# A change to a kernel

A Trainium2 kernel in raw Bass for eight cores. Each change is traced through the code before it is run; then its result is given, and at the end why.

## The inputs

From the reference program:

~~~python
kernel_name = 'mk_seq_preln_d1_jaxref_1024_e4e988'
~~~

The reference program's inputs, by name, type and shape, before any split over the cores:

~~~text
L0_attn_x: float32 [8, 2048, 1024]
L0_attn_Wq: float32 [1024, 1024]
L0_attn_bq: float32 [1024]
L0_attn_Wk: float32 [1024, 1024]
L0_attn_bk: float32 [1024]
L0_attn_Wv: float32 [1024, 1024]
L0_attn_bv: float32 [1024]
L0_attn_Wo: float32 [1024, 1024]
L0_attn_bo: float32 [1024]
L0_attn_g1: float32 [1024]
L0_attn_be1: float32 [1024]
L0_attn_W1: float32 [1024, 4096]
L0_attn_b1: float32 [4096]
L0_attn_W2: float32 [4096, 1024]
L0_attn_b2: float32 [1024]
L0_attn_g2: float32 [1024]
L0_attn_be2: float32 [1024]
L0_ffn_fast_b: float32 [16, 16]
L0_ffn_w_fc: float32 [4096, 1024]
L0_ffn_w_proj: float32 [1024, 4096]
L0_ffn_u: float32 [4096, 16]
L0_ffn_v: float32 [16, 1024]
L0_ffn_gate: float32 []
~~~

## The kernel

This version passes the check below. Parts that the changes do not touch are left out, as marked.

~~~python
import contextlib
import numpy as np
import concourse.bass as bass
import concourse.mybir as mybir
from concourse.bass_utils import run_bass_kernel_spmd
F32 = mybir.dt.float32
BF16 = mybir.dt.bfloat16
AF = mybir.ActivationFunctionType
ALU = mybir.AluOpType
AX = mybir.AxisListType
S, D, FF, NH, HD = 2048, 1024, 4096, 16, 64
ND, NF, NT = D // 128, FF // 128, S // 128
# ... lines 13 to 18 left out
SLABS = []
for _s in range(NT):
    SLABS += [("w1", 2 * _s, _s), ("w1", 2 * _s + 1, _s)]
    if 1 <= _s <= ND:
        SLABS.append(("wq", _s - 1, _s))
N_LOOP1 = len(SLABS)
for _s in range(2 * NT):
    SLABS.append(("w2", _s, NT + _s))
WQ_LAST = max(n for n, sl in enumerate(SLABS) if sl[0] == "wq")
def slab_buf(n):
    return n % 2 if n < N_LOOP1 else 0
def slab_turn(n):
    return sum(1 for m in range(n + 1) if slab_buf(m) == slab_buf(n))
def out_index(n):
    return sum(1 for sl in SLABS[:n] if sl[0] != "wq")
STAGES = []
for _kind, _g in [("W1", 0), ("W2", 0), ("W1", 1), ("W2", 1), ("FC", 0), ("PJ", 0),
                  ("W1", 2), ("W2", 2), ("FC", 1), ("PJ", 1), ("W1", 3), ("W2", 3),
                  ("FC", 2), ("PJ", 2), ("FC", 3), ("PJ", 3)]:
    if _kind in ("W1", "FC"):
        STAGES.append((_kind, _g, 0, NF))
    else:
        for _h in range(2):
            STAGES.append((_kind, _g, _h, 16 if _kind == "W2" else 8))
RING0 = [sum(st[3] for st in STAGES[:k]) for k in range(len(STAGES) + 1)]
MAIN0 = [NF * sum(1 for st in STAGES[:k] if st[0] in ("W1", "FC")) for k in range(len(STAGES) + 1)]
HALF0 = [4 * sum(1 for st in STAGES[:k] if st[0] in ("W2", "PJ")) for k in range(len(STAGES) + 1)]
# ... lines 46 to 56 stand in the diff
    def __init__(self, eng, sem):
        self.eng, self.sem, self.n = eng, sem, 0
    def after(self, ins):
        ins.then_inc(self.sem, 1)
        self.n += 1
        self.eng.wait_ge(self.sem, self.n)
# ... lines 63 to 66 left out
    def need(self, n):
        self.eng.wait_ge(self.sem, n)
def build_program():
    nc = bass.Bass("TRN2", target_bir_lowering=False)
    def ext(name, shape):
        return nc.dram_tensor(name, shape, F32, kind="ExternalInput").ap()
# ... lines 73 to 86 left out
    w1s_d = nc.dram_tensor("w1s", [NF, 128, 2048], BF16).ap()
    w2s_d = nc.dram_tensor("w2s", [2, NF // 2, 128, 2, 2, 512], BF16).ap()
    fcs_d = nc.dram_tensor("fcs", [NF, 128, 1152], BF16).ap()
    pjs_d = nc.dram_tensor("pjs", [2, NF // 4, 128, 4, 512], BF16).ap()
    a_d = nc.dram_tensor("a_res", [S, D], F32).ap()
    x1_d = nc.dram_tensor("x1_res", [S, D], F32).ap()
# ... lines 93 to 95 left out
    with contextlib.ExitStack() as ctx:
        en = ctx.enter_context
        def sem(name):
            return en(nc.semaphore(name))
        T_t = en(nc.sbuf_tensor("T", [128, 16384], F32))
        H_t = en(nc.sbuf_tensor("H", [128, 16384], F32))
        R_t = en(nc.sbuf_tensor("R", [128, 19456], F32))
# ... lines 103 to 115 left out
        veps, rs = col[:, 263:264], col[:, 264:265]
        negone, gate_c, fsum, nthr = col[:, 265:266], col[:, 266:267], col[:, 268:272], col[:, 272:273]
        fadd = col[:, 273:274]
        bnh = col[:, 274:298]
# ... lines 120 to 125 stand in the diff
            return ps[:, b * 512:(b + 1) * 512]
        def bankb(b):
            return psb[:, b * 1024:(b + 1) * 1024]
        def R(o, n=1024):
# ... lines 130 to 140 left out
        ZHL = Rb(13312)
        QHL = [Rb(13312), Rb(18432)]
# ... lines 143 to 160 left out
        ZH = [Rb(8192 + 512 * t, 512) for t in range(4)]
        ZL = [Rb(10240 + 512 * t, 512) for t in range(4)]
# ... lines 163 to 175 left out
        ws_in = [sem("ws_in0"), sem("ws_in1")]
        ws_hi, ws_split = sem("ws_hi"), sem("ws_split")
        wo_out = [sem("wo_out0"), sem("wo_out1")]
        consts, idb_ok, vfb_mm, vfb_ok = sem("consts"), sem("idb_ok"), sem("vfb_mm"), sem("vfb_ok")
# ... lines 180 to 185 stand in the diff
            sem("kq_rn"), sem("kq_n"))
        q_hi, q_lo, bq_in, bq_ok = sem("q_hi"), sem("q_lo"), sem("bq_in"), sem("bq_ok")
        wof_in, m_mm, m_hi, m_lo = sem("wof_in"), sem("m_mm"), sem("m_hi"), sem("m_lo")
        ps_in, ps_abs = [sem("ps_in0"), sem("ps_in1")], sem("ps_abs")
        xo_in, xo_b, orow_in = [sem("xo_in0"), sem("xo_in1")], sem("xo_b"), sem("orow_in")
        o_mm, p_ev, a_var, a_rs, a_ok, a_hi, a_lo = (
            sem("o_mm"), sem("p_ev"), sem("a_var"), sem("a_rs"), sem("a_ok"), sem("a_hi"),
            sem("a_lo"))
        a_out = [sem("a_out0"), sem("a_out1")]
        ring_in = [sem(f"ring_in{j}") for j in range(NR)]
        pe_step, tmp_ok, hp, half_ev = sem("pe_step"), sem("tmp_ok"), sem("hp"), sem("half_ev")
# ... lines 197 to 206 left out
        y_out = [sem(f"y_out{j}") for j in range(3)]
        l_x_in, x1_out = [sem("l_x_in0"), sem("l_x_in1")], [sem("x1_out0"), sem("x1_out1")]
        l_xb, l_v1, l_rs1, l_x1, l_v2, l_rs2, l_z, l_zh, l_zl = (
            sem("l_xb"), sem("l_v1"), sem("l_rs1"), sem("l_x1"), sem("l_v2"), sem("l_rs2"),
# ... lines 211 to 216 stand in the diff
                w1_part = min(done, NF // 2)
                eng.wait_ge(wo_out[b], 16 * w1_part + 32 * (done - w1_part))
        def wait_all_slabs(eng):
            for b in range(2):
                eng.wait_ge(wo_out[b], 16 * (NF // 2) + 32 * (NF // 2))
        PIECES = []
        for k, (kind, g, h, _) in enumerate(STAGES):
            if kind in ("W2", "PJ"):
                PIECES += [(kind, g, h, t) for t in range(4)]
        def y_stores_before(q, b):
            return sum(1 for j in range(q) if j % 3 == b and PIECES[j][0] == "PJ")
        def prog_sync(sy):
            def load_x(s):
                sy.dma_start(out=XS, in_=x_d[s * 128:(s + 1) * 128, :]).then_inc(x_in, 16)
            def load_slab(n):
                kind, i, _ = SLABS[n]
                if kind == "w1":
                    src = w1t_d[i].rearrange("p k f -> p (k f)")
                elif kind == "wq":
                    src = wq_d[i * 128:(i + 1) * 128, :]
                else:
                    src = w2_d[i * 128:(i + 1) * 128, :]
                sy.dma_start(out=WST[slab_buf(n)], in_=src).then_inc(ws_in[slab_buf(n)], 16)
            def store_slab(n):
                kind, i, _ = SLABS[n]
                o = out_index(n)
                sy.wait_ge(ws_split, n + 1)
                if kind == "w1":
                    sy.dma_start(out=w1s_d[i], in_=WOUT[o % 2]).then_inc(wo_out[o % 2], 16)
                elif kind == "w2":
                    w3 = WOUT[o % 2].rearrange("p (l c) -> p l c", l=2)
                    for h in range(2):
# ... lines 249 to 262 stand in the diff
                    sy.wait_ge(pw_split, m - 3)
                w = wv_d if m < ND else wk_d
                sy.dma_start(out=PST[m % 4], in_=w[(m % ND) * 128:(m % ND + 1) * 128, :]
                             ).then_inc(pw_in[m % 4], 16)
                if m == 5:
                    sy.dma_start(out=BV, in_=row("bv")).then_inc(bias_in, 16)
                    sy.dma_start(out=BK, in_=row("bk")).then_inc(bias_in, 16)
# ... lines 270 to 285 stand in the diff
            for k in range(ND):
                sy.dma_start(out=Wo[:, k * 1024:(k + 1) * 1024],
                             in_=wo_d[k * 128:(k + 1) * 128, :]).then_inc(wof_in, 16)
            def load_pj_stats(m):
# ... lines 290 to 293 left out
                             in_=wpj_d[j * 128:(j + 1) * 128, q * 512:(q + 1) * 512]
                             ).then_inc(ps_in[m % 2], 16)
            sy.wait_ge(kv_mm, NT)
            load_pj_stats(0)
# ... lines 298 to 303 stand in the diff
                if s == 12:
                    sy.wait_ge(m_mm, 2 * ND)
# ... lines 306 to 311 stand in the diff
            for k, (kind, g, h, ns) in enumerate(STAGES):
                for i in range(ns):
                    ring_src.append((kind, h, i))
            def load_ring(n):
                kind, h, i = ring_src[n]
                b = n % NR
                if kind == "W1":
                    src, dst = w1s_d[i], RINGb[b]
                elif kind == "W2":
                    src, dst = w2s_d[h, i].rearrange("p a l c -> p (a l c)"), RINGb[b]
                elif kind == "FC":
                    src, dst = fcs_d[i], RINGb[b][:, 0:1152]
                else:
                    src, dst = pjs_d[h, i].rearrange("p a c -> p (a c)"), RINGb[b]
                sy.dma_start(out=dst, in_=src).then_inc(ring_in[b], 16)
            sy.wait_ge(kq_mm, 4 * NT)
            sy.dma_start(out=G2, in_=row("g2")).then_inc(frow_in, 16)
# ... lines 329 to 339 stand in the diff
                                 in_=thr_pj, allow_slow_non_contiguous=True).then_inc(scr_out, 16)
                if s == 6:
                    sy.wait_ge(scr_out, 16)
                    sy.dma_start(out=SCROW, in_=scr_d.unsqueeze(0).partition_broadcast(128)
# ... lines 344 to 364 left out
            def store_pj(m):
                sy.wait_ge(pj_ot, m + 1)
                j, q = m // 4, m % 4
                for e in range(2):
                    sy.dma_start(out=pjs_d[j // 4, 2 * q + e, :, :,
# ... lines 370 to 377 stand in the diff
                    n = RING0[k] + i
                    if n + NR < RING0[-1]:
                        nk = ring_src[n + NR][0]
                        if nk == "W2" and n + NR == RING0[1]:
# ... lines 382 to 389 left out
                        sy.wait_ge(pe_step, n + 1)
                        load_ring(n + NR)
                    if k == 0:
                        if i + 2 < NF:
# ... lines 394 to 400 stand in the diff
                            store_fc(i - 1)
                    if k in (1, 2):
                        m = i if k == 1 else 16 + i
                        if m == 0:
# ... lines 405 to 407 left out
                                         in_=u_d.rearrange("(i p) r -> i p r", p=128)
                                         .transpose([1, 0, 2])).then_inc(u_in, 16)
                        if m + 2 < 32:
# ... lines 411 to 416 stand in the diff
                        if i % 4 == 3:
                            qd = i // 4
                            sy.wait_ge(u_ev, qd + 1)
# ... lines 420 to 423 left out
        def prog_pe(t):
            def transposes(j, src, b_hi=4, b_lo=5):
                hi, lo = src
                if j:
                    t.wait_ge(te_hi, j)
                for c in range(ND):
                    ins = t.transpose(bankb(b_hi)[:, c * 128:(c + 1) * 128],
                                      hi[:, c * 128:(c + 1) * 128], ident_b[:])
                ins.then_inc(tr_hi, 1)
                if j:
                    t.wait_ge(te_lo, j)
                for c in range(ND):
                    ins = t.transpose(bankb(b_lo)[:, c * 128:(c + 1) * 128],
                                      lo[:, c * 128:(c + 1) * 128], ident_b[:])
                ins.then_inc(tr_lo, 1)
            def both(buf):
                return buf[:, 0:1024], buf[:, 1024:2048]
            def project(s, b, j, wh, wl):
                ts = slice(s * 128, (s + 1) * 128)
                cols = slice(j * 512, (j + 1) * 512)
                for pi, (l, w) in enumerate(((0, wh), (1, wh), (0, wl))):
                    for k in range(ND):
                        ins = t.matmul(bank(b), T4[:, l, k, ts], wslab(w, k)[:, cols],
# ... lines 447 to 463 left out
            t.wait_ge(z_hi, 1)
            t.wait_ge(z_lo, 1)
            transposes(0, both(ZHL))
            t.wait_ge(pw_split, ND)
            t.wait_ge(consts, 1)
            for b in (6, 7):
# ... lines 470 to 487 stand in the diff
                for j in range(2):
                    if s:
                        t.wait_ge(kq_ev, 2 * (s - 1) + j + 1)
                    project(s, 2 + j, j, wk_h, wk_l).then_inc(kq_mm, 1)
            t.wait_ge(ws_split, WQ_LAST + 1)
            for s in range(NT):
                for j in range(2):
                    if s == 0:
                        t.wait_ge(v_ev, 2 * (NT - 1) + j + 1)
                    else:
                        t.wait_ge(kq_ev, 2 * NT + 2 * (s - 2) + j + 1)
# ... lines 499 to 512 stand in the diff
                            t.wait_ge(m_lo, 2 * (p - 1) + j + 1)
                        t.matmul(bank(6 + j), KVT[:, p * 128:(p + 1) * 128],
                                 Wo[:, p * 1024 + j * 512:p * 1024 + (j + 1) * 512],
# ... lines 516 to 536 stand in the diff
                for i in range(ns):
                    n = RING0[k] + i
                    slot = RINGb[n % NR]
                    if kind in ("W1", "FC"):
                        w = MAIN0[k] + i
                        b = base + i % 3
                        if i >= 3:
                            t.wait_ge(tmp_ok, w - 2)
                        elif k == 0:
                            t.wait_ge(p_ev, 2 * (NT - 2) + i + 1)
                        else:
                            t.wait_ge(half_ev, HALF0[k - 2] + i + 1)
                            if k - 1 in T2_STAGE:
                                t.wait_ge(t2_ok, T2_STAGE[k - 1] + 1)
# ... lines 551 to 559 stand in the diff
                                for c in range(ND):
                                    o = wl * 1024 + c * 128
                                    ins = t.matmul(bank(b), slot[:, o:o + 128],
                                                   T4[:, l, c, gcols],
                                                   start=(pi == 0 and c == 0),
                                                   stop=(pi == 2 and c == ND - 1))
                        else:
                            for l in range(2):
                                for c in range(ND):
                                    t.matmul(bank(b), slot[:, c * 128:(c + 1) * 128],
                                             T4[:, l, c, gcols], start=(l == 0 and c == 0),
# ... lines 571 to 574 left out
                    else:
                        t.wait_ge(ring_in[n % NR], 16 * (n // NR + 1))
                        per = 2 if kind == "W2" else 4
                        for e in range(per):
                            hi_i = i * per + e
                            if h == 0:
                                t.wait_ge(hp, MAIN0[k - 1] + hi_i + 1)
                            for tt in range(4):
                                if hi_i == 0:
                                    if h == 1:
                                        if tt == 0:
# ... lines 586 to 601 stand in the diff
                                        t.wait_ge(half_ev, HALF0[k - 2] + tt + 1)
                                b = base + tt
                                tk = slice(tt * 128, (tt + 1) * 128)
                                st_, sp_ = hi_i == 0, hi_i == NF - 1
                                hh, hl = h_pair(hi_i, 0)[:, tk], h_pair(hi_i, 1)[:, tk]
                                if kind == "W2":
# ... lines 608 to 611 left out
                                    ins = t.matmul(bank(b), hh, wl, start=False, stop=sp_)
                                else:
                                    wh = slot[:, e * 512:(e + 1) * 512]
# ... lines 615 to 625 stand in the diff
                                t.wait_ge(fc_tern, m + 1)
                                if m >= 2:
                                    t.wait_ge(fc_ot, m - 1)
# ... lines 629 to 633 left out
                    if k in (1, 2):
                        m0 = i if k == 1 else 16 + i
                        for m in ([m0 - 1] if i < 15 else [m0 - 1, m0]):
                            if m >= 0 and not (k == 2 and i == 0):
# ... lines 638 to 641 left out
                                if m in (0, 1):
                                    t.wait_ge(tmp_ok, MAIN0[1])
# ... lines 644 to 650 left out
                    if k == 3 and i % 4 == 2:
# ... lines 652 to 655 left out
                        else:
                            t.wait_ge(half_ev, HALF0[1] + 4)
                        for ii in range(4):
# ... lines 659 to 676 stand in the diff
                                ins = t.matmul(bank(other)[0:32, :], vfb[:, c * 32:(c + 1) * 32],
                                               T4[:, l, c, zc], start=(l == 0 and c == 0),
                                               stop=(l == 1 and c == ND - 1))
                        ins.then_inc(t2_mm, 1)
        def prog_act(a):
            st = Steps(a, act_own)
            def t_lo(j, s, b=5):
                a.wait_ge(tr_lo, j + 1)
                a.copy(T4[:, 1, :, s * 128:(s + 1) * 128],
                       bankb(b).rearrange("p (c t) -> p c t", c=ND)).then_inc(te_lo, 1)
            def z_affine(s):
                a.wait_ge(z_rs, s + 1)
# ... lines 689 to 696 stand in the diff
                w = wv_h if m < ND else wk_h
                a.copy(wslab(w, m % ND), PST[m % 4]).then_inc(pw_hi, 1)
            def slab_hi(n):
                kind, i, _ = SLABS[n]
# ... lines 701 to 710 left out
            def slabs_of(tile):
                for n, sl in enumerate(SLABS):
                    if sl[2] == tile:
                        slab_hi(n)
# ... lines 715 to 726 left out
            t_lo(0, 0)
# ... lines 728 to 731 left out
                p_hi(m)
            a.wait_ge(consts, 1)
            for s in range(NT):
# ... lines 735 to 742 stand in the diff
                if s == 0:
                    a.wait_ge(vfb_ok, 1)
                a.activation(Eb, Kb, AF.Exp, bias=negone).then_inc(kq_exp, 1)
                for n in slabs[2:]:
# ... lines 747 to 751 left out
                a.activation(PJST[m % 2], PJST[m % 2], AF.Abs, accum_out=pj_sum[:, m:m + 1]
                             ).then_inc(ps_abs, 1)
            for s in range(NT):
# ... lines 755 to 762 stand in the diff
                pj_abs(4 * s + 1)
                if 4 <= s < 4 + ND:
                    p = s - 4
                    if p == 0:
                        a.wait_ge(kv_mm, NT)
                    for j in range(2):
                        a.wait_ge(m_mm, 2 * p + j + 1)
# ... lines 770 to 789 stand in the diff
                if i == 0:
                    a.wait_ge(a_out[0], 16 * (NT // 2))
                else:
# ... lines 793 to 812 left out
            for k, (kind, g, h, ns) in enumerate(STAGES):
                base, other = 4 * (k % 2), 4 * ((k + 1) % 2)
                if k == 0:
                    fc_scale(0)
                for i in range(ns):
                    if kind in ("W1", "FC"):
                        w = MAIN0[k] + i
                        src = bank(base + i % 3)
                        a.wait_ge(pe_step, RING0[k] + i + 1)
                        if kind == "W1":
                            if w >= 2:
                                a.wait_ge(hp, w - 1)
                            a.activation(TMP[w % 2], src, AF.Gelu, bias=b1c[:, i:i + 1]
                                         ).then_inc(tmp_ok, 1)
                        else:
                            a.wait_ge(tmp_ok, w)
                            st.after(a.activation(RTMP, src, AF.Relu, scale=scn_fc[:, i:i + 1]))
                            a.wait_ge(hp, w - 1)
                            a.activation(TMP[w % 2], RTMP, AF.Square).then_inc(tmp_ok, 1)
                    if k == 0:
                        if i + 1 < NF:
# ... lines 834 to 842 stand in the diff
                        m0 = i if k == 1 else 16 + i
                        for m in ([m0 - 1] if i < 15 else [m0 - 1, m0]):
                            if m >= 0 and not (k == 2 and i == 0):
# ... lines 846 to 850 left out
                            a.wait_ge(ut_out, 16 * qd)
                        a.copy(UT[0:96, :], bankb(7)[0:96, 0:512]).then_inc(u_ev, 1)
                    if k in LN_STAGE and i % 8 == 5:
# ... lines 854 to 864 stand in the diff
                v.wait_ge(tr_hi, j + 1)
                v.tensor_copy(T4[:, 0, :, s * 128:(s + 1) * 128],
                              bankb(b).rearrange("p (c t) -> p c t", c=ND)).then_inc(te_hi, 1)
# ... lines 868 to 874 left out
            def z_low(s):
                v.wait_ge(z_hi, s + 1)
                v.tensor_tensor(ZHL[:, 1024:2048], XS, ZHL[:, 0:1024], ALU.subtract
                                ).then_inc(z_lo, 1)
# ... lines 879 to 883 left out
            def slab_lo(n):
                kind, i, _ = SLABS[n]
# ... lines 886 to 892 left out
            def slabs_of(tile):
                for n, sl in enumerate(SLABS):
                    if sl[2] == tile:
                        slab_lo(n)
# ... lines 897 to 920 left out
            t_hi(0, 0)
# ... lines 922 to 935 left out
            for s in range(NT):
# ... lines 937 to 939 left out
                    cols = slice(j * 512, (j + 1) * 512)
                    v.wait_ge(v_mm, 2 * s + j + 1)
                    v.tensor_tensor(Vb[:, cols], bank(j), BV[:, cols], ALU.add).then_inc(v_ev, 1)
# ... lines 943 to 950 stand in the diff
                    cols = slice(j * 512, (j + 1) * 512)
                    if j == 1 and s + 2 < NT:
                        z_low(s + 2)
# ... lines 954 to 957 left out
                for n in slabs[2:]:
# ... lines 959 to 961 left out
            def q_low(s):
                v.wait_ge(q_hi, s + 1)
                v.tensor_tensor(QHL[s % 2][:, 1024:2048], QN, QHL[s % 2][:, 0:1024], ALU.subtract
                                ).then_inc(q_lo, 1)
            v.wait_ge(bq_in, 16)
            st.after(v.tensor_scalar(BQ, BQ, 1.0, None, ALU.add))
            for s in range(NT):
# ... lines 969 to 974 left out
                slabs_of(NT + s)
                elu_u(NT + s, Qb)
                if s == 1:
                    v.wait_ge(kv_mm, NT)
                    v.memset(KVT, 0.0).then_inc(kvt_ok, 1)
                if s == 2:
                    v.wait_ge(kvt_ok, 1)
                    for p in range(ND):
                        src = bank(6 + p // 4)[:, (p % 4) * 128:(p % 4 + 1) * 128]
                        for e in range(2):
                            r = slice(64 * e, 64 * e + 64)
                            st.after(v.tensor_scalar(KVT[r, p * 128 + 64 * e:p * 128 + 64 * e + 64],
# ... lines 987 to 994 stand in the diff
                if 4 <= s < 4 + ND:
                    p = s - 4
                    for j in range(2):
# ... lines 998 to 1001 left out
                if s:
                    v.wait_ge(q_lo, s)
                else:
                    v.wait_ge(ws_split, N_LOOP1)
                elu_n(NT + s, QN, Qb)
            def a_low(s):
                v.wait_ge(a_hi, s + 1)
                v.tensor_tensor(QHL[s % 2][:, 1024:2048], PO[s % 2], QHL[s % 2][:, 0:1024],
                                ALU.subtract).then_inc(a_lo, 1)
# ... lines 1011 to 1017 left out
            for s in range(NT):
                P = PO[s % 2]
                v.wait_ge(xo_b, s + 1)
                if s >= 2:
                    v.wait_ge(a_out[s % 2], 16 * (s // 2))
                    v.wait_ge(a_lo, s - 1)
# ... lines 1024 to 1034 left out
                if s:
                    a_low(s - 1)
                pg = st.mark(v.scalar_tensor_tensor(P, P, mv[:, 0:1], G1, ALU.subtract, ALU.mult))
                st.need(pg)
# ... lines 1039 to 1046 stand in the diff
                    v.wait_ge(ps_abs, 64)
                    st.after(v.reduce_sum(sc_pj, pj_sum.rearrange("p (j q) -> p j q", q=8),
                                          axis=AX.X))
                    st.after(v.tensor_scalar(sc_pj, sc_pj, INV_FF, 1e-5, ALU.mult, ALU.max))
# ... lines 1051 to 1056 left out
            def fc_ternary(i):
# ... lines 1058 to 1063 left out
                elif i == 0:
# ... lines 1065 to 1075 left out
                ternary(PJ2[m % 2], sc_pj[:, m // 4:m // 4 + 1], TERN[m % 2], pj_tern)
            def w2_half(k, t):
                kind, g, h, ns = STAGES[k]
                q = HALF0[k] + t
# ... lines 1080 to 1085 stand in the diff
                st.after(v.tensor_tensor(dst, dst, B2[:, h * 512:(h + 1) * 512], ALU.add))
                return v.bn_stats(bnh[:, 6 * t:6 * t + 6] if h == 0 else bn6[:, 6:12], dst)
            def pj_half(k, t):
                kind, g, h, ns = STAGES[k]
# ... lines 1090 to 1096 left out
            def ln_step(k, i):
                g, t, part = LN_STAGE[k], i // 8, i % 8
                lt = 4 * g + t
# ... lines 1100 to 1106 left out
                elif part == 1:
# ... lines 1108 to 1111 left out
                elif part == 2:
                    v.wait_ge(l_rs1, lt + 1)
                    v.wait_ge(l_xb, lt + 1)
# ... lines 1115 to 1118 left out
                    v.wait_ge(l_x1, 2 * lt + 2)
# ... lines 1120 to 1123 left out
                elif part == 4:
                    v.wait_ge(l_rs2, lt + 1)
                    if lt:
                        v.wait_ge(l_zh, lt)
                    v.tensor_scalar(ZT, X, mv2[:, 0:1], rs, ALU.subtract, ALU.mult
                                    ).then_inc(l_z, 1)
                elif part == 6:
                    v.wait_ge(l_zh, lt + 1)
                    v.wait_ge(l_z, lt + 1)
                    v.tensor_tensor(ZL[t], ZT, ZH[t], ALU.subtract).then_inc(l_zl, 1)
# ... lines 1134 to 1153 left out
            for k, (kind, g, h, ns) in enumerate(STAGES):
                other = 4 * ((k + 1) % 2)
                if kind in ("W2", "PJ") and h == 1:
                    for tt in range(4):
                        if kind == "W2":
                            st.after(w2_half(k - 1, tt))
                        else:
                            if tt == 0 and k == stage_of("PJ", 0, 1):
                                v.wait_ge(scr_in, 16)
                            pj_half(k - 1, tt)
# ... lines 1164 to 1172 stand in the diff
                        pj_half(k - 1, i // 2)
                    if k in LN_STAGE:
                        if k == 3 and i == 0:
                            for b in range(2):
                                v.wait_ge(pjs_out[b], 32 * 16)
                        ln_step(k, i)
                        if k == 3 and i == 0:
# ... lines 1180 to 1190 stand in the diff
                        st.after(v.tensor_copy(T2[64:96, :], bank(other)[0:32, :]))
                        v.tensor_tensor(T2[32:64, :], bank(other)[0:32, :], T2[0:32, :],
                                        ALU.subtract).then_inc(t2_ok, 1)
                    if kind in ("W1", "FC"):
                        w = MAIN0[k] + i
                        v.wait_ge(tmp_ok, w + 1)
# ... lines 1197 to 1199 left out
            for tt in range(4):
                pj_half(len(STAGES) - 1, tt)
        def prog_pool(gp):
# ... lines 1203 to 1229 left out
            def load_piece(q):
                kind, g, h, t = PIECES[q]
                if q >= 3:
                    if PIECES[q - 3][0] == "W2":
# ... lines 1234 to 1236 left out
                lt = 4 * g + t
                rows = slice(lt * 128, (lt + 1) * 128)
                if kind == "W2":
                    src = a_d
                else:
                    src = x1_d
                    gp.wait_ge(x1_out[lt % 2], 16 * (lt // 2 + 1))
                gp.dma_start(out=PIECE[q % 3], in_=src[rows, h * 512:(h + 1) * 512]
                             ).then_inc(pc_in[q % 3], 16)
            def store_y(q):
                kind, g, h, t = PIECES[q]
                lt = 4 * g + t
                gp.wait_ge(half_ev, q + 1)
                gp.dma_start(out=y_d[lt * 128:(lt + 1) * 128, h * 512:(h + 1) * 512],
                             in_=PIECE[q % 3]).then_inc(y_out[q % 3], 16)
            def load_x2(lt):
                if lt >= 2:
                    gp.wait_ge(x1_out[lt % 2], 16 * (lt // 2))
                    gp.wait_ge(l_z, lt - 1)
                gp.dma_start(out=X2[lt % 2], in_=x_d[lt * 128:(lt + 1) * 128, :]
                             ).then_inc(l_x_in[lt % 2], 16)
            def ln_tile(lt):
                gp.wait_ge(l_x_in[lt % 2], 16 * (lt // 2 + 1))
                gp.tensor_tensor(X2[lt % 2], X2[lt % 2], BE2, ALU.add).then_inc(l_xb, 1)
                gp.wait_ge(l_v1, lt + 1)
                gp.tensor_tensor(rs, veps, half_pow[:, 0:1], ALU.pow).then_inc(l_rs1, 1)
                gp.wait_ge(l_x1, 2 * lt + 2)
                gp.dma_start(out=x1_d[lt * 128:(lt + 1) * 128, :], in_=X2[lt % 2]
                             ).then_inc(x1_out[lt % 2], 16)
                gp.wait_ge(l_v2, lt + 1)
# ... lines 1267 to 1273 left out
            for k, (kind, g, h, ns) in enumerate(STAGES):
                if kind == "W2" and h == 1:
# ... lines 1276 to 1282 left out
                if k in LN_STAGE:
                    for t in range(4):
                        lt = 4 * LN_STAGE[k] + t
                        if lt >= 1 and lt + 1 < NT and lt + 1 >= 2:
                            load_x2(lt + 1)
                        q = HALF0[k - 1] + t
                        load_piece(q + 3)
                        ln_tile(lt)
# ... lines 1291 to 1346 left out
~~~

## The check

Each version is built for the chip and then run in the instruction-level simulator with its race detector on. The run must end, and the outputs must be finite and agree with the reference within bounds. A version can fail by a data race, a semaphore race, a deadlock, NaN or inf, wrong values, a read of memory that it has not written, or a refusal by the build. The simulator fills memory that was never written with NaN and refuses most reads of bytes that still belong to an earlier tile.

## Change 1, to the kernel above

~~~diff
--- before.py
+++ after.py
@@ -46,11 +46,8 @@
 def stage_of(kind, g, h=0):
     return next(k for k, st in enumerate(STAGES) if st[:3] == (kind, g, h))
 LN_STAGE = {stage_of("W2", g, 1) + 1: g for g in range(G)}
-ZT_STAGE = {k + 1: g for k, g in LN_STAGE.items()}
 T2_STAGE = {k + 2: g for k, g in LN_STAGE.items()}
 YEV_STAGE = {stage_of("PJ", g, 1) + 1: g for g in range(G)}
-def zt_slot(kind, t):
-    return 2 * t + 2 if kind == "W2" else t + 1
 def t2_slot(kind):
     return 6 if kind == "W2" else 3
 class Steps:
@@ -120,6 +117,7 @@
         thr_pj = col[:, 298:306]
         mv2 = col[:, 306:308]
         T4 = T_t[:].bitcast(BF16).rearrange("p (l c t) -> p l c t", l=2, c=ND)
+        T16 = T_t[:].bitcast(BF16).rearrange("p (m t) -> p m t", m=2 * ND)
         Hb = H_t[:].bitcast(BF16)
         psb = ps[:].bitcast(BF16)
         def bank(b):
@@ -180,6 +178,7 @@
         z_var, z_rs, z_f, z_hi, z_lo = (sem("z_var"), sem("z_rs"), sem("z_f"), sem("z_hi"),
                                         sem("z_lo"))
         tr_hi, tr_lo, te_hi, te_lo = sem("tr_hi"), sem("tr_lo"), sem("te_hi"), sem("te_lo")
+        td = [sem("td0"), sem("td1")]
         v_mm, v_ev, kv_mm, kvt_ok = sem("v_mm"), sem("v_ev"), sem("kv_mm"), sem("kvt_ok")
         kq_mm, kq_ev, kq_exp, kq_u, kq_sq, kq_ss, kq_rn, kq_n = (
             sem("kq_mm"), sem("kq_ev"), sem("kq_exp"), sem("kq_u"), sem("kq_sq"), sem("kq_ss"),
@@ -211,6 +210,13 @@
             sem("l_z"), sem("l_zh"), sem("l_zl"))
         t2_mm, t2_ok = sem("t2_mm"), sem("t2_ok")
         dve_own, act_own, pool_own = sem("dve_own"), sem("act_own"), sem("pool_own")
+        def td_count(j):
+            return sum(16 if m < 3 * NT else 32 for m in range(2 - j % 2, j + 1, 2))
+        def wait_tile(eng, j):
+            eng.wait_ge(td[j % 2], td_count(j))
+        def wait_group(eng, j):
+            wait_tile(eng, j - 1)
+            wait_tile(eng, j)
         def wait_slab_out(eng, o):
             b, done = o % 2, o // 2
             if done:
@@ -249,14 +255,23 @@
                         sy.dma_start(out=w2s_d[h, i // 2, :, i % 2],
                                      in_=w3[:, :, h * 512:(h + 1) * 512]
                                      ).then_inc(wo_out[o % 2], 16)
+            def next_slab(n):
+                store_slab(n)
+                if n + 2 <= N_LOOP1:
+                    load_slab(n + 2)
+                elif N_LOOP1 <= n < len(SLABS) - 1:
+                    load_slab(n + 1)
             def slabs_of(tile):
                 for n, sl in enumerate(SLABS):
                     if sl[2] == tile:
-                        store_slab(n)
-                        if n + 2 <= N_LOOP1:
-                            load_slab(n + 2)
-                        elif N_LOOP1 <= n < len(SLABS) - 1:
-                            load_slab(n + 1)
+                        next_slab(n)
+            def transpose_tile(j, src, ready, count):
+                if j >= 3:
+                    wait_tile(sy, j - 2)
+                sy.wait_ge(ready, count)
+                c0 = (j % NT) * 128
+                sy.dma_start(out=T16[:, :, c0:c0 + 128], in_=src, transpose=True
+                             ).then_inc(td[j % 2], 16)
             load_x(0)
             for m in range(2 * ND):
                 if m >= 4:
@@ -270,16 +285,22 @@
                 if m == 8:
                     sy.wait_ge(z_lo, 1)
                     load_x(1)
+            sy.wait_ge(z_lo, 2)
+            transpose_tile(1, ZHL, z_lo, 2)
+            load_x(2)
             sy.wait_ge(pw_split, 2 * ND)
             load_slab(0)
             load_slab(1)
-            sy.wait_ge(z_lo, 2)
-            load_x(2)
-            for s in range(NT):
-                slabs_of(s)
+            for s in range(NT):
+                slabs = [n for n, sl in enumerate(SLABS) if sl[2] == s]
+                for n in slabs[:2]:
+                    next_slab(n)
+                if s + 2 < NT:
+                    transpose_tile(s + 2, ZHL, z_lo, s + 3)
                 if s + 3 < NT:
-                    sy.wait_ge(z_lo, s + 3)
                     load_x(s + 3)
+                for n in slabs[2:]:
+                    next_slab(n)
             sy.wait_ge(kq_ev, 2 * NT)
             sy.dma_start(out=BQ, in_=row("bq")).then_inc(bq_in, 16)
             sy.wait_ge(kq_mm, 2 * NT)
@@ -298,6 +319,8 @@
             load_pj_stats(1)
             for s in range(NT):
                 slabs_of(NT + s)
+                if s:
+                    transpose_tile(NT + s - 1, QHL[(s - 1) % 2], q_lo, s)
                 for m in range(4 * s + 2, 4 * s + 6):
                     if m < 64:
                         load_pj_stats(m)
@@ -306,6 +329,7 @@
                     for nm, dst in (("bo", BO), ("g1", G1), ("be1", BE1)):
                         sy.dma_start(out=dst, in_=row(nm)).then_inc(orow_in, 16)
                     sy.dma_start(out=XO[0], in_=x_d[0:128, :]).then_inc(xo_in[0], 16)
+            transpose_tile(2 * NT - 1, QHL[1], q_lo, NT)
             sy.wait_ge(kq_n, 4 * NT)
             sy.dma_start(out=XO[1], in_=x_d[128:256, :]).then_inc(xo_in[1], 16)
             ring_src = []
@@ -329,11 +353,13 @@
             sy.dma_start(out=BE2, in_=row("be2")).then_inc(frow_in, 16)
             sy.dma_start(out=B2, in_=row("b2")).then_inc(frow_in, 16)
             for s in range(NT):
-                slabs_of(2 * NT + s)
                 if s + 2 < NT:
                     sy.wait_ge(p_ev, 2 * (s + 1))
                     sy.dma_start(out=XO[s % 2], in_=x_d[(s + 2) * 128:(s + 3) * 128, :]
                                  ).then_inc(xo_in[s % 2], 16)
+                if s:
+                    transpose_tile(2 * NT + s - 1, QHL[(s - 1) % 2], a_lo, s)
+                slabs_of(2 * NT + s)
                 if s == 3:
                     sy.wait_ge(spj_ok, 1)
                     sy.dma_start(out=scr_d.rearrange("(j p) -> j p", p=128).transpose([1, 0]),
@@ -370,8 +396,8 @@
                                            (j % 4) * 128:(j % 4 + 1) * 128],
                                  in_=OUTT[m % 2][:, e * 512:(e + 1) * 512]
                                  .rearrange("p (a c) -> p a c", a=4)).then_inc(pjs_out[m % 2], 16)
+            transpose_tile(3 * NT - 1, QHL[1], a_lo, NT)
             load_fc(0)
-            sy.wait_ge(q_lo, NT)
             load_fc(1)
             for k, (kind, g, h, ns) in enumerate(STAGES):
                 for i in range(ns):
@@ -394,7 +420,7 @@
                             load_fc(i + 2)
                         if i == 10:
                             sy.wait_ge(p_ev, 2 * NT)
-                            sy.wait_ge(tr_lo, 3 * NT)
+                            wait_tile(sy, 3 * NT - 1)
                             load_pj(0)
                             load_pj(1)
                         if i:
@@ -411,6 +437,15 @@
                             load_pj(m + 2)
                         if m:
                             store_pj(m - 1)
+                    if k in LN_STAGE and i % 8 == 7:
+                        tt = i // 8
+                        j = 3 * NT + 4 * LN_STAGE[k] + tt
+                        wait_tile(sy, j - 2)
+                        sy.wait_ge(l_zl, j - 3 * NT + 1)
+                        c0 = (j % NT) * 128
+                        for l, z in enumerate((ZH[tt], ZL[tt])):
+                            sy.dma_start(out=T4[:, l, :, c0:c0 + 128], in_=z, transpose=True
+                                         ).then_inc(td[j % 2], 16)
                     if k == 3:
                         if i == 0:
                             store_pj(31)
@@ -470,18 +505,17 @@
                 t.matmul(bank(b), zeros_b[:], wv_h[:, 0:512], start=True, stop=False,
                          skip_group_check=True)
             for s in range(NT):
-                t.wait_ge(te_hi, s + 1)
-                t.wait_ge(te_lo, s + 1)
+                if s:
+                    wait_tile(t, s)
+                else:
+                    t.wait_ge(te_hi, 1)
+                    t.wait_ge(te_lo, 1)
                 for j in range(2):
                     if s:
                         t.wait_ge(v_ev, 2 * (s - 1) + j + 1)
                     project(s, j, j, wv_h, wv_l).then_inc(v_mm, 1)
                 if s:
                     kv_product(s - 1)
-                if s + 1 < NT:
-                    t.wait_ge(z_hi, s + 2)
-                    t.wait_ge(z_lo, s + 2)
-                    transposes(s + 1, both(ZHL))
                 if s == 0:
                     t.wait_ge(pw_split, 2 * ND)
                     t.wait_ge(vfb_ok, 1)
@@ -499,14 +533,10 @@
                     project(s, 2 * (s % 2) + j, j, wq_h, wq_l).then_inc(kq_mm, 1)
                 if s == 0:
                     kv_product(NT - 1)
-                if s >= 2:
-                    t.wait_ge(q_hi, s - 1)
-                    t.wait_ge(q_lo, s - 1)
-                    transposes(NT + s - 2, both(QHL[s % 2]))
                 if 4 <= s < 4 + ND:
                     p = s - 4
                     if p == 0:
-                        t.wait_ge(kvt_ok, 1)
+                        t.wait_ge(kvt_ok, 2)
                         t.wait_ge(wof_in, 16 * ND)
                     for j in range(2):
                         if p:
@@ -516,21 +546,13 @@
                                  start=True, stop=True).then_inc(m_mm, 1)
             t.wait_ge(m_lo, 2 * ND)
             for s in range(NT):
-                t.wait_ge(te_hi, NT + s + 1)
-                t.wait_ge(te_lo, NT + s + 1)
+                wait_tile(t, NT + s)
                 for j in range(2):
                     if s < 2:
                         t.wait_ge(kq_ev, 2 * NT + 2 * (NT - 2 + s) + j + 1)
                     else:
                         t.wait_ge(p_ev, 2 * (s - 2) + j + 1)
                     project(s, 2 * (s % 2) + j, j, M_h, M_l).then_inc(o_mm, 1)
-                if s < 2:
-                    t.wait_ge(q_hi, NT - 2 + s + 1)
-                    t.wait_ge(q_lo, NT - 2 + s + 1)
-                else:
-                    t.wait_ge(a_hi, s - 1)
-                    t.wait_ge(a_lo, s - 1)
-                transposes(2 * NT + s - 2, both(QHL[s % 2]))
             for k, (kind, g, h, ns) in enumerate(STAGES):
                 base, other = 4 * (k % 2), 4 * ((k + 1) % 2)
                 gcols = slice(g * GS, (g + 1) * GS)
@@ -551,9 +573,7 @@
                             if k == 3 and i < 2:
                                 t.wait_ge(pj_ot, 31 + (1 if i else 0))
                         if i == 0:
-                            j_last = 2 * NT + 4 * g + 4 if kind == "W1" else 3 * NT + 4 * g + 4
-                            t.wait_ge(te_hi, j_last)
-                            t.wait_ge(te_lo, j_last)
+                            wait_group(t, (2 * NT if kind == "W1" else 3 * NT) + 4 * g + 3)
                         t.wait_ge(ring_in[n % NR], 16 * (n // NR + 1))
                         if kind == "W1":
                             for pi, (wl, l) in enumerate(((0, 0), (0, 1), (1, 0))):
@@ -586,16 +606,9 @@
                                             t.wait_ge(tmp_ok, MAIN0[k])
                                         if tt == 2 and k == 2:
                                             t.wait_ge(pj_ot, 16)
-                                        if tt == 2 and k - 1 in ZT_STAGE:
-                                            zg = ZT_STAGE[k - 1]
-                                            t.wait_ge(te_hi, 3 * NT + 4 * zg + 4)
-                                            t.wait_ge(te_lo, 3 * NT + 4 * zg + 4)
                                         if tt == 3 and k == 5:
                                             t.wait_ge(u_ev, 8)
                                     elif k == 1:
-                                        if tt == 0:
-                                            t.wait_ge(te_hi, 3 * NT)
-                                            t.wait_ge(te_lo, 3 * NT)
                                         if tt == 2:
                                             t.wait_ge(fc_ot, NF)
                                     elif k >= 3:
@@ -615,11 +628,6 @@
                                     t.matmul(bank(b), hh, wh, start=st_, stop=False)
                                     ins = t.matmul(bank(b), hl, wh, start=False, stop=sp_)
                         ins.then_inc(pe_step, 1)
-                    if k == 0 and i in (2, 4):
-                        s = NT - 2 + i // 2 - 1
-                        t.wait_ge(a_hi, s + 1)
-                        t.wait_ge(a_lo, s + 1)
-                        transposes(2 * NT + s, both(QHL[s % 2]))
                     if k == 0:
                         for m in ([i - 1] if i < NF - 1 else [i - 1, i]):
                             if m >= 0:
@@ -659,18 +667,10 @@
                             ins = t.transpose(bankb(7)[0:96, ii * 128:(ii + 1) * 128],
                                               UST[:, ii * 96:(ii + 1) * 96], ident_b[:])
                         ins.then_inc(u_tr, 1)
-                    if k in ZT_STAGE:
-                        zg = ZT_STAGE[k]
-                        for tt in range(4):
-                            if i == zt_slot(kind, tt):
-                                if tt == 0:
-                                    t.wait_ge(tmp_ok, MAIN0[k])
-                                t.wait_ge(l_zl, 4 * zg + tt + 1)
-                                transposes(3 * NT + 4 * zg + tt, (ZH[tt], ZL[tt]),
-                                           other + 2, other + 3)
                     if k in T2_STAGE and i == t2_slot(kind):
                         zg = T2_STAGE[k]
                         t.wait_ge(half_ev, HALF0[k - 1] + 1)
+                        wait_group(t, 3 * NT + 4 * zg + 3)
                         zc = slice(zg * GS, (zg + 1) * GS)
                         for l in range(2):
                             for c in range(ND):
@@ -689,8 +689,10 @@
                 a.activation(XS, XS, AF.Identity, bias=nmr0[:, s:s + 1], scale=rstd0[:, s:s + 1]
                              ).then_inc(z_f, 1)
                 a.wait_ge(z_f, s + 1)
-                if s:
-                    a.wait_ge(tr_lo, s)
+                if s == 1:
+                    a.wait_ge(tr_lo, 1)
+                elif s:
+                    wait_tile(a, s - 1)
                 a.copy(ZHL[:, 0:1024], XS).then_inc(z_hi, 1)
             def p_hi(m):
                 a.wait_ge(pw_in[m % 4], 16 * (m // 4 + 1))
@@ -735,8 +737,6 @@
                 slabs = [n for n, sl in enumerate(SLABS) if sl[2] == s]
                 for n in slabs[:2]:
                     slab_hi(n)
-                if s + 1 < NT:
-                    t_lo(s + 1, s + 1)
                 if s + 2 < NT:
                     z_affine(s + 2)
                 a.wait_ge(kq_ev, 2 * (s + 1))
@@ -755,8 +755,6 @@
                 slabs_of(NT + s)
                 a.wait_ge(kq_ev, 2 * NT + 2 * (s + 1))
                 a.activation(Eb, Qb, AF.Exp, bias=negone).then_inc(kq_exp, 1)
-                if s >= 2:
-                    t_lo(NT + s - 2, s - 2)
                 a.wait_ge(kq_u, NT + s + 1)
                 a.activation(Eb, Qb, AF.Square, bias=negone).then_inc(kq_sq, 1)
                 pj_abs(4 * s)
@@ -770,20 +768,17 @@
                         a.copy(wslab(M_h, p)[:, j * 512:(j + 1) * 512], bank(6 + j)
                                ).then_inc(m_hi, 1)
                 a.wait_ge(kq_n, 2 * (NT + s + 1))
-                if s < 2:
-                    a.wait_ge(tr_lo, NT)
+                if s != 1:
+                    wait_tile(a, NT - 1 if s == 0 else NT + s - 2)
+                else:
                     a.wait_ge(v_ev, 2 * NT)
-                else:
-                    a.wait_ge(tr_lo, NT + s - 1)
                 a.copy(QHL[s % 2][:, 0:1024], QN).then_inc(q_hi, 1)
                 pj_abs(4 * s + 2)
                 pj_abs(4 * s + 3)
             for s in range(NT):
                 slabs_of(2 * NT + s)
-                j = 2 * NT + s - 2
-                t_lo(j, j % NT)
                 a.wait_ge(a_ok, s + 1)
-                a.wait_ge(tr_lo, 2 * NT + s - 1)
+                wait_tile(a, 2 * NT + s - 2)
                 a.copy(QHL[s % 2][:, 0:1024], PO[s % 2]).then_inc(a_hi, 1)
             def fc_scale(i):
                 a.wait_ge(fs_in[i % 2], 16 * (i // 2 + 1))
@@ -834,9 +829,6 @@
                             fc_scale(i + 1)
                         if i:
                             fc_out(i - 1)
-                        if i in (2, 4):
-                            j = 3 * NT - 2 + i // 2 - 1
-                            t_lo(j, j % NT)
                         if i == NF - 1:
                             fc_out(i)
                     if k in (1, 2):
@@ -854,11 +846,6 @@
                         lt = 4 * LN_STAGE[k] + i // 8
                         a.wait_ge(l_z, lt + 1)
                         a.copy(ZH[i // 8], ZT).then_inc(l_zh, 1)
-                    if k in ZT_STAGE:
-                        for tt in range(4):
-                            if i == zt_slot(kind, tt):
-                                lt = 4 * ZT_STAGE[k] + tt
-                                t_lo(3 * NT + lt, lt, other + 3)
         def prog_dve(v):
             st = Steps(v, dve_own)
             def t_hi(j, s, b=4):
@@ -943,8 +930,6 @@
                 slabs = [n for n, sl in enumerate(SLABS) if sl[2] == s]
                 for n in slabs[:2]:
                     slab_lo(n)
-                if s + 1 < NT:
-                    t_hi(s + 1, s + 1)
                 if s + 2 < NT:
                     z_stats(s + 2)
                 for j in range(2):
@@ -987,8 +972,6 @@
                                                      src[r, 64 * e:64 * e + 64], 0.125, None,
                                                      ALU.mult))
                     v.memset(mv2, 0.0).then_inc(kvt_ok, 1)
-                if s >= 2:
-                    t_hi(NT + s - 2, s - 2)
                 elu_ss(NT + s)
                 if s:
                     q_low(s - 1)
@@ -1039,8 +1022,6 @@
                 v.wait_ge(a_rs, s + 1)
                 v.scalar_tensor_tensor(P, P, rs, BE1, ALU.mult, ALU.add).then_inc(a_ok, 1)
                 slabs_of(2 * NT + s)
-                j = 2 * NT + s - 2
-                t_hi(j, j % NT)
                 if s + 1 < NT:
                     x_scaled(s + 1)
                 if s == 1:
@@ -1080,6 +1061,8 @@
                 dst = (PH0 if h == 0 else PH1)[t]
                 v.wait_ge(pe_step, RING0[k] + ns)
                 v.wait_ge(pc_in[q % 3], 16 * (q // 3 + 1))
+                if g:
+                    wait_tile(v, 3 * NT + 4 * (g - 1) + t)
                 v.tensor_tensor(dst, bank(4 * (k % 2) + t), PIECE[q % 3], ALU.add
                                 ).then_inc(half_ev, 1)
                 v.wait_ge(half_ev, q + 1)
@@ -1164,9 +1147,6 @@
                 for i in range(ns):
                     if k == 0:
                         fc_ternary(i)
-                        if i in (2, 4):
-                            j = 3 * NT - 2 + i // 2 - 1
-                            t_hi(j, j % NT)
                     if k in (1, 2):
                         pj_ternary(i if k == 1 else 16 + i)
                     if k in YEV_STAGE and i in (0, 2, 4, 6):
@@ -1180,11 +1160,6 @@
                             v.memset(UT[96:128, :], 0.0)
                         if k == 3 and i % 4 == 1:
                             u_stack(i // 4)
-                    if k in ZT_STAGE:
-                        for tt in range(4):
-                            if i == zt_slot(kind, tt):
-                                lt = 4 * ZT_STAGE[k] + tt
-                                t_hi(3 * NT + lt, lt, other + 2)
                     if k in T2_STAGE and i == t2_slot(kind):
                         v.wait_ge(t2_mm, T2_STAGE[k] + 1)
                         st.after(v.tensor_copy(T2[0:32, :], bank(other)[0:32, :]))
~~~

### Trace

1. Hunks in order.
- ZT_STAGE and zt_slot are dropped.
- T16 is a new view of T: [128, 16, 128] bf16. New semaphores are td[0] and td[1].
- td_count, wait_tile and wait_group are added.
- Sync gains next_slab and transpose_tile. It issues DMA transposes of ZHL and QHL for tiles 1..47, and of ZH/ZL for the LN tiles 48..63. Slab order moves.
- PE loses every transpose except tile 0 and waits on td instead; kvt_ok goes from 1 to 2.
- ACT loses t_lo and waits on td before rewriting ZHL or QHL.
- DVE loses t_hi; w2_half gains a wait for g>0.

2. Counts. `range(2 - j % 2, j + 1, 2)`: j=1 gives {1}, 16; j=2 gives {2}, 16; j=3 gives {1,3}, 32. Tile 0 goes through the PE and is rightly absent. j=47 gives 24*16=384. j=48 gives 23*16+32=400, matching two DMAs of 16 each. Can two tiles of one parity mix their increments? `if j >= 3: wait_tile(sy, j - 2)`, and the LN hunk has `wait_tile(sy, j - 2)`. The earlier tile is therefore complete before the next starts, and every wait asks for a full total. No value that a wait asks for has two meanings.

3. Operands. ZHL is [128, 2048] bf16 and T16[:, :, c0:c0+128] is [128, 16, 128], where m = l*8+c. Source column l*1024+c*128+p goes to partition p, block m, which is the layout the PE route wrote into T4. ZH is 512 fp32 words, 1024 bf16, into an 8-block view. The Trainium skill's DMA page asks for 2-byte data, an SBUF destination, an SP or ACT queue, 16-multiple partitions and 32-byte alignment. 128 columns of bf16 are 256 bytes, so offsets meet it. All these transposes come from sync, hence one transposing stream. The skill does not say how a three-dimensional destination is checked by the builder; some risk stays there.

4. Start of the V phase. Sync waits z_lo 2 before pw_split 16. Could that hang? All 16 weight loads and load_x(1) are already issued, so DVE and ACT can proceed. Tile 1 then moves, and load_x(2) follows z_lo 2. At s=0: slabs 0 and 1, then tile 2 on z_lo 3. DVE's z_low(2) waits z_hi 3; ACT's z_affine(2) does `wait_tile(a, s - 1)`, tile 1, already issued. At s=1, slab 4 (wq) is handled after tile 3, as DVE handles slabs[2:] after z_low. At s=13 tile 15 goes and no x load follows. In this loop XS is reloaded only after the z_lo wait inside transpose_tile. This phase advances.

5. ZHL reuse: z_affine(1) waits tr_lo 1 (the PE read tile 0), and later ones wait tile s-1. The DVE half waits z_hi, so it inherits the order.

6. Q phase. Sync at s sends tile 16+s-1 on q_lo s, made by q_low(s-1) in DVE trip s. It needs q_hi s from ACT trip s-1, whose pj_abs(4s-4) and (4s-3) use loads sync issued at trip s-2 (or the preloads for s=1). No circle. ACT waits tile 15 at s=0, v_ev 32 at s=1, tile 16+s-2 after that; the last was issued at sync trip s-1. Writing T column s-1 follows Q evaluation of that tile, so PE has finished reading it.

7. kvt_ok 2: DVE's first increment is the KVT memset at s=1, the second `v.memset(mv2, 0.0)` at s=2, after the st.after copies from banks 6 and 7. PE's p=0 therefore sees KVT complete and the banks drained, replacing what te waits implied.

8. O phase. Sync at s waits p_ev 2(s+1), then a_lo s, then stores slab 2NT+s. DVE trip s runs a_low(s-1) before slabs_of(2NT+s); a_low(s-1) needs a_hi s from ACT trip s-1, whose slab was loaded by sync at trip s-2. It advances. PE reads tile NT+s after its td wait. ACT rewrites QHL after tile 32+s-2.

9. Tail of O. transpose_tile(47) stands before load_fc(0) and waits a_lo 16. The printed lines show a_low(s-1) only for s up to 15; the call for tile 15 is left out, so whether it precedes the first need for fc data cannot be seen.

10. Buffer release after O: `wait_tile(sy, 3 * NT - 1)` replaces `tr_lo >= 3*NT`. td[1] at 384 counts only odd tiles. Is tile 46, read from QHL[0] at 13312, covered? transpose_tile(47) waits tile 45 and ACT's last wait is tile 45. Sync itself waits tile 46 only at stage 3, i=7. If a buffer written earlier than that overlaps 13312..14335, no wait on tile 46's own count orders the write after the read. The old tr_lo 48 pairs naturally with QHL[1], but the definition of the load_pj buffer is left out. This remains the sharpest open risk, not a shown fault.

11. W1 starts. wait_group(2NT+4g+3) waits one even and one odd tile; cumulative counts cover all four. FC and T2 use 3NT+4g+3 the same way.

12. PSUM. Removed te waits guarded banks 4/5 at k=1 and two banks at ZT stages. Banks 4/5 were last used by tile 0, drained under te_hi 1 and te_lo 1. Bank 7 at k=5 keeps `u_ev, 8`, and bank 6 has the tmp_ok wait. At k=8 bank 3 was last used in stage 4, drained by DVE at stage 5; PE at k=7 waits hp from stage 6, later on DVE. The same argument serves k=14 and k=20.

13. LN transposes. At k=3, i=7 sync waits l_zl 1; DVE makes it at i=6, after ACT's i=5 copy. The u_ev wait comes later in the same trip and ACT's turns need only earlier ut stores. T columns of group g are free: l_zl follows w2_half, which follows pe_step past W1. ZH/ZL reuse at the next group: `if g: wait_tile(v, 3 * NT + 4 * (g - 1) + t)` precedes half_ev, which leads to l_z and ACT's copy. At g=1 DVE is in stage 5 and all four tiles went out in stage 3.

14. Weighing. Printed counts, orders and layouts hold. The riskiest shown access is the DMA read of ZH/ZL against the next group's rewrite, closed by the w2_half wait. The open points are tile 46's buffer, the hidden a_low(15) and the builder's view of the destination. The forecast is a pass, with a data race on QHL[0] as the leading alternative.

Verdict before the run: it passes the check (chance of passing: 60 in 100).

### Result

The version passed the check. It also gave the right result on a Trainium2 chip.

## Why change 1 passed

A near version failed with a data race:

~~~text
RaceCondition: Single-core race (core 0)
READ(R) without proper synchronization with prior op WRITE(R) which is DVE instruction #309, but this READ is only synchronized with DVE instructions through #306.
Prior Instruction I-20426 : DVE TensorScalarPtr out=[dt.float32@R_set+14336:[[19456, 64], [1, 64]]] in=[dt.float32@ps_set+3072:[[4096, 64], [1, 64]], 0.125] op0=AluOpType.mult reverse0=False op1=AluOpType.bypass reverse1=False apply_transpose=False is_tensor_scalar_addr=False is_scalar_tensor_tensor=False is_tensor_tensor_scan=False negate_second_output=False  update:S[dve_own]++1
[cut]
~~~

From that version to this one:

~~~diff
--- before.py
+++ after.py
@@ -537,5 +537,5 @@
                     p = s - 4
                     if p == 0:
-                        t.wait_ge(kvt_ok, 1)
+                        t.wait_ge(kvt_ok, 2)
                         t.wait_ge(wof_in, 16 * ND)
                     for j in range(2):
~~~

The place that the near version breaks is the first `m_mm` matmul on the tensor engine, which reads KVT. DVE fills KVT in two steps: a memset to zero at s == 1, which raises `kvt_ok` to 1, then the 0.125 copies from banks 6 and 7 at s == 2. Each copy is waited through `st.after`, and `v.memset(mv2, 0.0).then_inc(kvt_ok, 1)` raises the count to 2 only after the last one.

A wait for 1 therefore proves the zeroing and none of the copies. Before the change, PE at s == 4 first ran `transposes(NT + s - 2, ...)`, whose `t.wait_ge(te_hi, j)` with j = 18 needed DVE's `t_hi` of trip 3, later than the copies. The diff removes that transpose and that `t_hi` call, so this indirect order goes.

`t.wait_ge(kvt_ok, 2)` replaces it. The near version waits for 1, and its message names the write: DVE #309, op0 mult by 0.125, from `ps_set+3072`, which is bank 6, the shape of the first KVT copy. The read is synchronized only through #306. The reader is cut off, but the two versions differ only in PE's wait just before the p == 0 matmul, whose `KVT[:, p * 128:(p + 1) * 128]` covers the columns of this write. The rule, that a read must be ordered after the write it consumes, comes from the message; which count proves it comes from the code. The near version on a chip: not run.

The trace in hindsight. The forecast was right. Step 7 decided it: it counted both `kvt_ok` increments and said they replace what the te waits implied. Step 14 nevertheless ranked the ZH/ZL rewrite as the riskiest shown access.

Step 1, "PE loses every transpose except tile 0", is false: the printed PE code still transposes `UST` into bank 7. Its "ACT loses t_lo" and "DVE loses t_hi" go too far as well, since `t_lo(0, 0)` and `t_hi(0, 0)` stay for tile 0. Its shape for T16 is also false: 32768 bf16 per partition split with m = 16 give [128, 16, 2048], and [128, 16, 128] is only the slice that step 3 describes. Step 8, "Sync at s waits p_ev 2(s+1)", holds only for s up to 13, under `if s + 2 < NT`.

The result settles that the builder accepts the three-dimensional destination, that the detector found no race on tile 46's buffer and that the run did not hang at `a_low` of tile 15. Steps 9 and 10 rested on left-out lines, and step 12's "last used by tile 0" did too.

To carry over. When transposes move off the tensor engine and their semaphore waits go with them, list what each removed wait also ordered, and check that each remaining wait's count covers the last write, not an earlier zeroing on the same semaphore.
